# A change to a kernel

A Trainium2 kernel in raw Bass. Each change is traced through the code before it is run; then its result is given, and at the end why.

## The inputs

The reference program's inputs, by name, type and shape:

~~~text
x: float32 [8, 56, 128]
ctx_512: float32 [8, 1500, 64]
L0_attn_Wq: float32 [128, 128]
L0_attn_bq: float32 [128]
L0_attn_Wk: float32 [128, 128]
L0_attn_bk: float32 [128]
L0_attn_Wv: float32 [128, 128]
L0_attn_bv: float32 [128]
L0_attn_Wo: float32 [128, 128]
L0_attn_bo: float32 [128]
L0_xattn_ln1_g: float32 [128]
L0_xattn_ln1_b: float32 [128]
L0_xattn_ln2_g: float32 [128]
L0_xattn_ln2_b: float32 [128]
L0_xattn_a1_wq: float32 [16, 128, 32]
L0_xattn_a1_wk: float32 [16, 128, 32]
L0_xattn_a1_wv: float32 [16, 128, 32]
L0_xattn_a1_li1_w: float32 [512, 128]
L0_xattn_a1_li1_b: float32 [128]
L0_xattn_a1_lnx_g: float32 [128]
L0_xattn_a1_lnx_b: float32 [128]
L0_xattn_a1_lny_g: float32 [128]
L0_xattn_a1_lny_b: float32 [128]
L0_xattn_a1_ln3_g: float32 [128]
L0_xattn_a1_ln3_b: float32 [128]
L0_xattn_a1_li2_w: float32 [128, 512]
L0_xattn_a1_li2_b: float32 [512]
L0_xattn_a1_li3_w: float32 [512, 128]
L0_xattn_a1_li3_b: float32 [128]
L0_xattn_a2_wq: float32 [16, 128, 32]
L0_xattn_a2_wk: float32 [16, 64, 32]
L0_xattn_a2_wv: float32 [16, 64, 32]
L0_xattn_a2_li1_w: float32 [512, 128]
L0_xattn_a2_li1_b: float32 [128]
L0_xattn_a2_lnx_g: float32 [128]
L0_xattn_a2_lnx_b: float32 [128]
L0_xattn_a2_lny_g: float32 [64]
L0_xattn_a2_lny_b: float32 [64]
L0_xattn_a2_ln3_g: float32 [128]
L0_xattn_a2_ln3_b: float32 [128]
L0_xattn_a2_li2_w: float32 [128, 512]
L0_xattn_a2_li2_b: float32 [512]
L0_xattn_a2_li3_w: float32 [512, 128]
L0_xattn_a2_li3_b: float32 [128]
L0_ffn_weight: float32 [128, 128]
L0_ffn_bias: float32 [128]
L1_attn_conv_w: float32 [128, 4]
L1_attn_gate_w: float32 [128, 128]
L1_attn_gate_b: float32 [128]
L1_attn_mlp_up_w: float32 [512, 128]
L1_attn_mlp_up_b: float32 [512]
L1_attn_mlp_down_w: float32 [128, 512]
L1_attn_mlp_down_b: float32 [128]
L1_attn_state_in_w: float32 [512, 128]
L1_attn_state_out_w: float32 [128, 512]
L1_attn_state_decay_logit: float32 [4]
L1_attn_read_bits_w: float32 [18, 128]
L1_attn_write_bits_w: float32 [18, 128]
L1_attn_qkey_w: float32 [32, 128]
L1_attn_wkey_w: float32 [32, 128]
L1_attn_value_w: float32 [32, 128]
L1_attn_mem_out_w: float32 [128, 32]
L1_attn_write_gate_w: float32 [1, 128]
L1_attn_write_gate_b: float32 [1]
L1_attn_gate_long_w: float32 [1, 128]
L1_attn_gate_long_b: float32 [1]
L1_attn_gate_mem_w: float32 [1, 128]
L1_attn_gate_mem_b: float32 [1]
L1_xattn_Wq: float32 [128, 128]
L1_xattn_bq: float32 [128]
L1_xattn_Wk: float32 [64, 128]
L1_xattn_bk: float32 [128]
L1_xattn_Wv: float32 [64, 128]
L1_xattn_bv: float32 [128]
L1_xattn_Wo: float32 [128, 128]
L1_xattn_bo: float32 [128]
L1_ffn_gate_weight: float32 [8, 128]
L1_ffn_w_gate: float32 [8, 64, 128]
L1_ffn_w_up: float32 [8, 64, 128]
L1_ffn_w_down: float32 [8, 128, 64]
L1_ffn_ws_gate: float32 [128, 128]
L1_ffn_ws_up: float32 [128, 128]
L1_ffn_ws_down: float32 [128, 128]
~~~

## The kernel

This version passes the check below. Parts that the changes do not touch are left out, as marked.

~~~python
import itertools
from contextlib import ExitStack
import concourse.bass as bass
from concourse import mybir
F32 = mybir.dt.float32
BF16 = mybir.dt.bfloat16
I32 = mybir.dt.int32
ALU = mybir.AluOpType
ACT = mybir.ActivationFunctionType
X_AXIS = mybir.AxisListType.X
XY_AXES = mybir.AxisListType.XY
BATCH, SEQ, DM, CTX, CD = 8, 56, 128, 1500, 64
N = BATCH * SEQ
# ... lines 14 to 16 left out
CHUNKS, CP = 12, 125
# ... lines 18 to 21 left out
RING = 4
TOKENS = 3
# ... lines 24 to 30 left out
        self.sem, self.products, self.made = sem, products, 0
# ... lines 32 to 37 left out
def build(nc, packs, where, ctx512, out):
    with ExitStack() as ctx:
        def sb(name, shape, dt=F32):
            return ctx.enter_context(nc.sbuf_tensor(name, shape, dt))
        def sem(name):
            return ctx.enter_context(nc.semaphore(name))
        def sig(name, products):
            return Signal(sem(name), products)
        params = {p: sb("w_" + p, list(a.shape)) for p, a in packs.items() if p != "fifth"}
        params["fifth"] = params["third"][:, 0:packs["fifth"].shape[1]]
        def past_fifth():
            at = packs["fifth"].shape[1]
            for n in (128, 768, 896):
                yield params["third"][:, at:at + n].bitcast(BF16)
                at += n
            assert at <= packs["third"].shape[1], at
        wk16, key_low, q_split = past_fifth()
        q_plain = params["first"][:, 0:N // 2].bitcast(BF16)
        q_heads = params["fourth"][:, 0:HALF * (BATCH - 1)].bitcast(BF16).rearrange("p (b n) -> p b n", b=BATCH - 1)
        wk16 = wk16.rearrange("p (w n) -> p w n", w=2)
        q_split = q_split.rearrange("p (g t) -> p g t", g=4)
        def par(name, lo=0, hi=None, rows=128):
            p, at, n = where[name]
            return params[p][0:rows, at + lo:at + (n if hi is None else hi)]
        def col(name, j=0, rows=128):
            return par(name, j, j + 1, rows)
# ... lines 64 to 70 stand in the diff
        grouped = [words[:, 3072 * i:3072 * i + 3072].bitcast(BF16).rearrange("p (g t) -> p g t", g=4) for i in range(2)]
        tokmem = sb("tok", [128, TOKENS, CHUNKS * 64])
        token_rows = [tokmem[:, i, :].bitcast(BF16) for i in range(TOKENS)]
        tok = [t[0:CP].rearrange("p (c d) -> p c d", d=128) for t in token_rows]
        highmem = sb("tok_high", [CP, TOKENS, CHUNKS * 65 // 2])
        tok1 = [highmem[:, i, :].bitcast(BF16).rearrange("p (c d) -> p c d", d=65) for i in range(TOKENS)]
        ident16 = sb("ident16", [128, 128], BF16)
# ... lines 78 to 83 stand in the diff
        t2 = sb("t2", [128, NP])
        x1 = sb("x1", [128, NP])
        xa = sb("xa", [128, NP])
        xn = sb("xn", [128, NP])
        yn = sb("yn", [128, NP])
        xo = sb("xo", [128, NP])
        x2 = sb("x2", [128, NP])
        sq = sb("sq", [128, N])
        lv = sb("lv", [128, N])
        rstd = sb("rstd", [128, N])
        qT = sb("qT", [128, TILES, NP])
        kT = sb("kT", [128, TILES, NP])
        oT = sb("oT", [128, TILES, N])
        hm = kT[:, :, 0:N]
        qmem = qT[:, :, :].rearrange("p a b -> p (a b)")
        def spare(lo, shape, rows=128):
            n = shape[0] * (shape[1] if len(shape) > 1 else 1)
            v = qmem[0:rows, lo:lo + n]
            return v.rearrange("p (a b) -> p a b", b=shape[1]) if len(shape) > 1 else v
        SCRATCH = 11300
        scratch = sb("scratch", [128, SCRATCH])
        class Region:
            def __init__(self):
                self.at = 0
            def take(self, shape, dt=F32, rows=128):
# ... lines 109 to 132 left out
        CR = {}
        for i in range(2):
            CR["ya", i] = R.take([CHUNKS * 128], BF16)
            CR["yb", i] = R.take([CHUNKS * 128], BF16)
        held = R.at
        for i in range(2):
            CR["qa", i] = R.take([896], BF16)
            CR["qb", i] = R.take([896], BF16)
        CR["p"] = R.take([RING, 896])
        CR["pl"] = R.take([RING, 896], BF16)
# ... lines 143 to 145 left out
        un = kT[:, 0, 0:ROWT * CD].rearrange("p (r d) -> p r d", d=CD)
        rec = R.take([8])
        def p_high(slot):
            return CR["p"][0:CP, slot, :].bitcast(BF16).rearrange("p (n two) -> p n two", two=2)[:, :, 1]
# ... lines 150 to 155 stand in the diff
            [sem(f"ln_{n}{p}") for p in range(2)] for n in ("cen", "sq", "var", "log", "rstd"))
        own_log, own_rstd = sem("own_log"), sem("own_rstd")
        tok_ones = sem("token_ones")
        tok_scaled = sem("token_scaled")
        y_ones = sem("y_ones")
        def y_ones_set(pool):
            for i in range(2):
                nc.gpsimd.memset(CR["yb", i][64:65, :], 1.0).then_inc(y_ones, 1)
# ... lines 164 to 169 left out
        def keep_warm(n, b=2, constant=None):
            constant = par("mean").bitcast(BF16) if constant is None else constant
            for _ in range(n):
                nc.tensor.matmul(bank(b, 256), constant[:, 0:128], constant, start=True, stop=True)
        HALVES = (slice(0, N // 2), slice(N // 2, N))
# ... lines 175 to 177 left out
        LEAD = (slice(0, 2 * SEQ), slice(2 * SEQ, N))
# ... lines 179 to 220 left out
        def sq_act(act, k, p, x=None, ready=None):
# ... lines 222 to 226 left out
            nc.scalar.activation(sq[:, cols], cen(k, p) if x is None else x[:, cols], ACT.Square).then_inc(ln_sq[p], 1)
# ... lines 228 to 273 left out
        def attn0_pe(pe):
# ... lines 275 to 277 left out
            for name in "qk":
                if name == "q":
                    pe.wait_ge(loaded["first"], 16)
# ... lines 281 to 377 left out
        def context_sum(dve, g):
            dve.wait_ge(raw_loaded[g], 32)
            nc.vector.tensor_reduce(csum[:, crows(g)], raw[:, crows(g), :], X_AXIS, ALU.add).then_inc(cx_sum, 1)
        def context_center(pool, g):
# ... lines 382 to 385 left out
            nc.gpsimd.tensor_tensor(nrm[:, crows(g), :], raw[:, crows(g), :], bc(csum[:, crows(g)], CD),
                                    ALU.subtract).then_inc(cx_cen, 1)
# ... lines 388 to 396 left out
        def context_rstd(act, part):
            act.wait_ge(cx_var, 2 * part + 2)
            half = slice(48 * part, 48 * part + 48)
            nc.scalar.activation(cvar[:, half], cvar[:, half], ACT.Ln, scale=1.0 / CD,
                                 bias=col("eps", 0, CP)).then_inc(cx_log, 1)
# ... lines 402 to 494 left out
        def self_act(act):
# ... lines 496 to 500 left out
            for p in pairs:
                act.wait_ge(a1_pe.sem, a1_pe.count(f"v{p}"))
                dst, src = value_half(0, p)
                nc.scalar.activation(dst, src, ACT.Copy).then_inc(*a1_act.done(f"v{p}"))
# ... lines 505 to 514 left out
            def output_copy(p):
                act.wait_ge(a1_pe.sem, a1_pe.count(f"o{p}"))
                nc.scalar.activation(oT[:, :, 112 * p:112 * p + 112],
                                     bank(6, 448).rearrange("p (j t) -> p j t", t=112),
                                     ACT.Copy).then_inc(*a1_act.done(f"o{p}"))
# ... lines 520 to 549 left out
        def self_dve(dve):
# ... lines 551 to 554 left out
            for p in pairs:
                dve.wait_ge(a1_pe.sem, a1_pe.count(f"v{p}"))
                dst, src = value_half(1, p)
                nc.vector.tensor_copy(dst, src).then_inc(*a1_dve.done(f"v{p}"))
# ... lines 559 to 616 left out
        class Mlp:
# ... lines 618 to 690 left out
            def run_dve(self, dve, w, x):
                norm_dve(dve, self.k, xn, self.dve, "h", w + "_ln3_g", w + "_ln3_b")
                dve.wait_ge(self.dve.sem, self.dve.count("h1"))
                nc.vector.tensor_tensor(t1[:, 0:N], xo[:, 0:N], x[:, 0:N], ALU.add).then_inc(*self.dve.done("sum"))
            def residual_dve(self, dve, w, p, outer_of=None):
# ... lines 696 to 700 left out
                if outer_of is not None:
                    dve.wait_ge(self.dve.sem, self.dve.count(f"res{p}"))
                    nc.vector.tensor_tensor(t1[:, cols], t1[:, cols], outer_of[:, cols], ALU.add).then_inc(outer, 1)
# ... lines 704 to 769 left out
        FRONT = [("Q", 0), ("Q", 1)] + [("M", u) for u in range(21)] + [("A", 0), ("A", 1)]
# ... lines 771 to 785 left out
        class Cross:
# ... lines 787 to 849 left out
            def pe_unit(self, pe, u, idx, b):
# ... lines 851 to 860 left out
                if kind == "Q":
                    if b:
                        self.wait_freed(pe, idx - 2)
                    for n in range(8):
                        for half in range(2):
                            j, r = n // 2, 2 * half + n % 2
                            rows = slice(64 * half, 64 * half + 64)
# ... lines 868 to 886 left out
                elif kind == "A":
# ... lines 888 to 893 left out
                elif kind == "N":
# ... lines 895 to 907 left out
                mm.then_inc(self.aux_ready, 1)
            def wait_low(self, pe, n):
                on_pool = self.low_on_pool(n)
                count = sum(self.low_on_pool(m) == on_pool for m in range(n + 1))
# ... lines 912 to 918 stand in the diff
                    if c == 0 and b:
                        pe.wait_ge(self.mean_set, b)
                    if c == 0:
                        pe.wait_ge(self.tok1_set, 2 * b + 2)
                    high = p_high(n % RING)
                    for r in range(ROWT):
                        rows = high[:, 128 * r:128 * r + 128]
                        nc.tensor.matmul(psum[:, sums, 65 * r:65 * r + 65], rows, t1[:, c, :],
                                         start=(c == 0 and r == 0), stop=False, skip_group_check=True)
                        nc.tensor.matmul(psum[:, sums, 65 * r:65 * r + 64], rows, t[:, c, 0:64],
                                         start=False, stop=False, skip_group_check=True)
                else:
                    self.wait_low(pe, n)
                    for r in range(ROWT):
                        mm = nc.tensor.matmul(psum[:, sums, 65 * r:65 * r + 65],
                                              CR["pl"][0:CP, n % RING, 128 * r:128 * r + 128], t1[:, c, :],
                                              start=False, stop=(c == CHUNKS - 1), skip_group_check=True)
                    mm.then_inc(self.pv_done, 1)
            def front_pe(self, pe, act_done, beside):
                pe.wait_ge(act_done.sem, act_done.count("qa"))
                pe.wait_ge(key_scaled, 1)
                for k, u in enumerate(FRONT):
# ... lines 941 to 956 left out
            def run_pe(self, pe, start, projection=None):
# ... lines 958 to 985 left out
                if projection is not None:
                    done = self.index("O", 0, BATCH - 2)
                    pe.wait_ge(self.probs, CHUNKS * BATCH)
                    projection(0, [HALVES[0]], self.act_freed, self.freed_by_act(done))
                    projection(1, [slice(N // 2, N - SEQ)], self.act_freed, self.freed_by_act(done))
                if projection is None:
                    pe.wait_ge(self.probs, CHUNKS * BATCH)
# ... lines 993 to 996 left out
                for unit in self.last:
                    keep_warm(4, 2 if projection is None else 4)
                    self.pe_unit(pe, *unit)
                if projection is None:
                    keep_warm(WARM_G, 2)
            def act_unit(self, act, u, idx, b):
                kind, k = u
                B, i = self.home(idx), b % 2
                if kind == "Q":
# ... lines 1006 to 1008 left out
                    cols = slice(HALF * k, HALF * k + HALF)
                    nc.scalar.activation(CR["qa", i][0:64, cols], bank(B, HALF, 64), ACT.Copy)
                    ins = nc.scalar.activation(CR["qa", i][64:128, cols], bank(B, HALF, 64), ACT.Copy)
# ... lines 1012 to 1017 stand in the diff
                kind, k = u
                B, i = self.home(idx), b % 2
                lo, hi = (0, 512) if k == 0 else (512, 896)
                act.wait_ge(self.aux_ready, idx + 1)
                if kind == "A":
                    tile, row = self.shift_row(i)
                    nc.scalar.activation(tile[row:row + 1, lo:hi], psum[row:row + 1, B, 0:hi - lo], ACT.Copy
                                         ).then_inc(self.act_freed, 1)
                elif kind == "N":
                    if b:
                        act.wait_ge(self.aux_ready, self.index("O", 0, b - 1) + 1)
                    for odd in range(2):
# ... lines 1030 to 1032 left out
                        if self is cross1:
                            ins = nc.scalar.activation(mine, sums, ACT.Identity, bias=col("lnyb", 0, 64),
                                                       scale=col("lnyg", 0, 64))
                        else:
                            ins = nc.scalar.activation(mine, sums, ACT.Copy)
                        ins.then_inc(self.mean_turned, 1)
                else:
                    nc.scalar.activation(oT[:, :, 56 * b:56 * b + 56],
                                         psum[:, B, 0:224].rearrange("p (j t) -> p j t", t=56), ACT.Copy
                                         ).then_inc(self.act_freed, 1)
            def front_high_act(self, act):
                act.wait_ge(self.aux_ready, 1)
                nc.scalar.activation(CR["qa", 0][0:64, 0:HALF], bank(self.home(0), HALF, 64), ACT.Copy
# ... lines 1046 to 1054 stand in the diff
                    self.high_act(act, b + 1, 1)
                if c == 8 and b < BATCH - 2:
                    self.high_act(act, b + 2, 0)
                if (b, c) == (1, 4):
                    decay_act(act)
                if (b, c) == (0, 4):
# ... lines 1061 to 1066 stand in the diff
                    b, c = n // CHUNKS, n % CHUNKS
                    units = self.units_of(b, c)
                    act.wait_ge(self.scores, n + 1)
                    if n >= RING:
                        act.wait_ge(self.pv_done, n - RING + 1)
                    S = 2 + 2 * (n % 2)
                    nc.scalar.activation(CR["p"][0:CP, n % RING, :].rearrange("p (f n) -> p f n", f=2),
                                         psum[0:CP, S:S + 2, 0:HALF], ACT.Exp).then_inc(self.probs, 1)
# ... lines 1075 to 1081 left out
            def low_part(self, eng, ops, n, done):
                eng.wait_ge(self.probs, n + 1)
                if n >= RING:
                    eng.wait_ge(self.pv_done, n - RING + 1)
                ops.tensor_tensor(CR["pl"][0:CP, n % RING, :], CR["p"][0:CP, n % RING, :], p_high(n % RING),
                                  ALU.subtract).then_inc(done, 1)
            def dve_unit(self, dve, u, idx, b):
                kind, k = u
                B, i = self.home(idx), b % 2
                if kind == "Q":
                    dve.wait_ge(self.q_high, 2 * (b - 1) + k + 1)
                    cols = slice(HALF * k, HALF * k + HALF)
                    nc.vector.tensor_tensor(CR["qb", i][0:64, cols], bank(B, HALF, 64), CR["qa", i][0:64, cols],
                                            ALU.subtract).then_inc(self.aux_freed, 1)
# ... lines 1096 to 1103 left out
            def mean(self, dve, b):
                sums = psum[:, 6, 0:65 * ROWT].rearrange("p (r d) -> p r d", d=65)
                dve.wait_ge(self.pv_done, CHUNKS * (b + 1))
# ... lines 1107 to 1111 left out
            def front_low_dve(self, dve, k):
                dve.wait_ge(self.front_act, 1)
                cols = slice(HALF * k, HALF * k + HALF)
                nc.vector.tensor_tensor(CR["qb", 0][0:64, cols], bank(self.home(k), HALF, 64), CR["qa", 0][0:64, cols],
                                        ALU.subtract).then_inc(self.front_low, 1)
# ... lines 1117 to 1137 left out
            def run_dve(self, dve, projected=None):
# ... lines 1139 to 1152 left out
                self.mean(dve, BATCH - 1)
                if projected is not None:
                    projected()
            def scale_tokens(self, pool, b, k):
                at = slice(CHUNKS * b + 6 * k, CHUNKS * b + 6 * k + 6)
                nc.gpsimd.tensor_tensor(nrm[:, at, :], nrm[:, at, :], bc(crstd[:, at], CD), ALU.mult
                                        ).then_inc(tok_scaled, 1)
            def split_tokens(self, pool, b, k):
                i, lot = b % TOKENS, slice(6 * k, 6 * k + 6)
                at = slice(CHUNKS * b + 6 * k, CHUNKS * b + 6 * k + 6)
                src = self.src[:, at, :]
                if self is cross1:
                    self.scale_tokens(pool, b, k)
# ... lines 1166 to 1178 stand in the diff
                nc.gpsimd.tensor_tensor(tok[i][:, lot, 0:64], self.src[:, CHUNKS * b + 6 * k:CHUNKS * b + 6 * k + 6, :],
                                        tok[i][:, lot, 64:128], ALU.subtract).then_inc(self.tok_set, 1)
            def run_pool(self, pool):
                for n in range(CHUNKS * BATCH):
# ... lines 1183 to 1192 stand in the diff
                        pool.wait_ge(cx_rstd, 2)
                    self.split_tokens(pool, b + 2, int(c > 1))
            def turn_tokens(self, sp, b):
                sp.wait_ge(self.tok_set, 2 * b + 2)
                if b >= 2:
                    sp.wait_ge(self.scores, CHUNKS * (b - 1))
                sp.dma_start_transpose(chunks_of(CR["ya", b % 2]), token_rows[b % TOKENS]
                                       ).then_inc(self.ya_in, 16)
                sp.wait_ge(self.ya_in, 16 * (b + 1))
                sp.dma_start(CR["yb", b % 2][0:64, :], CR["ya", b % 2][64:128, :]).then_inc(self.yb_in, 16)
            def total_units(self):
                return self.freed_by_act(len(self.order) - 1)
        class KeyCross(Cross):
            units_last, second_high = (), (2, 3)
            def __init__(self, tag, src, wv):
                super().__init__(tag, src, None, wv)
                self.key_high, self.q_block, self.q_max, self.q_pool = (
# ... lines 1210 to 1221 stand in the diff
                    if b == 0 and c < 2:
                        lots += [[("K", 0)], [("K", 1)]] if c == 0 else [[("K", 2)]]
                    if b and c == 3:
                        lots += [[]] * (1 - len(lots)) + [[("N", 0)]]
                    if b and c == 5:
                        lots += [[("O", 0)]]
                    if b < BATCH - 2 and c in (9, 10):
                        lots += [[]] * (2 - len(lots)) + ([[("K", 0)]] if c == 9 else [[("K", 1)], [("K", 2)]])
                return at
            def owner(self, kind, b, c):
                return b - 1 if kind in "NO" else b + 2 if kind == "K" and c >= 8 else b + 1
            def slot(self, h):
# ... lines 1234 to 1247 stand in the diff
                return list(itertools.chain(*self.steps[b][c]))
            def home(self, idx):
                kind, k = self.order[idx][0]
                if idx >= len(self.front):
                    return SIDE[idx % 3]
                return (4, 5, 6)[k] if kind == "K" else (0, 6, 4)[(idx - 3) % 3]
            def shift_row(self, i):
                return CR["qa", i], 96
            def block_queries(self, i):
                return CR["qa", i]
            def plain_queries(self, b):
                return q_heads[:, b - 1, :] if b else CR["qb", 0]
            def keys_high(self, i):
                return CR["yb", i]
            def keys_done(self, b):
                return self.freed(self.index("K", 2, b))
            def pe_unit(self, pe, u, idx, b):
# ... lines 1265 to 1271 left out
                elif idx >= 6:
# ... lines 1273 to 1278 left out
                    nc.tensor.matmul(bank(B), wk16[:, 0, :], CR["ya", i][:, cols], start=True, stop=False)
                    mm = nc.tensor.matmul(bank(B), wk16[:, 1, :], CR["ya", i][:, cols], start=False, stop=True)
                else:
                    if b == 0:
                        keep_warm(3 if k else 8, 5)
                    if k == 0:
                        pe.wait_ge(self.q_pool if b else self.q_max, max(b, 1))
# ... lines 1286 to 1311 left out
            def act_unit(self, act, u, idx, b):
                kind, k = u
                if kind != "K":
# ... lines 1315 to 1321 left out
            def blocks_act(self, act, b, heads):
                act.wait_ge(q_low, 1 if b < 2 else 2)
                for h in heads:
                    blocks = self.block_queries(b % 2)[0:96, :].rearrange("p (g h t) -> p g h t", g=4, h=4)
                    ins = nc.scalar.activation(blocks[:, :, h, :], q_split[0:96, :, 56 * b:56 * b + 56], ACT.Identity,
                                               bias=0.0, scale=col("x_mask", h, 96))
# ... lines 1328 to 1336 stand in the diff
                    self.blocks_act(act, b + 1, (c - 4,))
            def dve_unit(self, dve, u, idx, b):
                kind, k = u
                if kind != "K":
# ... lines 1341 to 1345 left out
                cols = slice(512 * k, 512 * k + 512)
                nc.vector.scalar_tensor_tensor(key_low[:, cols], bank(self.home(idx)), col("x_bk"),
                                               self.keys_high(b % 2)[:, cols], ALU.add, ALU.subtract
                                               ).then_inc(self.aux_freed, 1)
            def plain_by(self, eng, ops, b, done):
                eng.wait_ge(q_high, 1 if b < 2 else 2)
                ops.tensor_tensor(self.plain_queries(b).rearrange("p (h t) -> p h t", h=HEADS),
                                  q_plain[:, 56 * b:56 * b + 56].unsqueeze(1).to_broadcast([128, HEADS, SEQ]),
                                  par("x_heads").bitcast(BF16).rearrange("p (h t) -> p h t", h=HEADS), ALU.mult
                                  ).then_inc(done, 1)
            def front_dve_run(self, dve, beside):
                for k in range(2):
                    self.dve_unit(dve, ("K", k), k, 0)
                self.plain_by(dve, nc.vector, 0, self.q_max)
                self.dve_unit(dve, ("K", 2), 2, 0)
                for k, u in enumerate(self.front[3:]):
                    for step in beside.get(u, ()):
                        step()
                    if not self.on_act(u):
                        self.dve_unit(dve, u, k + 3, 0)
# ... lines 1366 to 1375 stand in the diff
                if b >= 2:
                    sp.wait_ge(self.scores, CHUNKS * (b - 1))
                for g in range(4):
                    for lot, part in enumerate((self.keys_high(b % 2), key_low, self.keys_high(b % 2))):
                        sp.dma_start(grouped[b % 2][32 * lot:32 * lot + 32, g, :], part[32 * g:32 * g + 32, :]
# ... lines 1381 to 1388 left out
        cross1 = Cross("cross1", nrm, "a2_wk", "a2_wv")
        cross2 = KeyCross("cross2", raw, "x_wv")
        REST = (3, 1, 7, 3)
# ... lines 1392 to 1405 left out
        def lead_queries_act(act, scale, s, done):
            act.wait_ge(s.sem, s.count("qa1"))
            nc.scalar.activation(qT[:, 0:4, LEAD[0]], bank(4, 448).rearrange("p (j t) -> p j t", t=112),
                                 ACT.Copy, scale=scale).then_inc(*done.done("qa"))
# ... lines 1410 to 1437 left out
        def grouped_act(act, p):
            for g in range(4):
                act.wait_ge(q3.sem, q3.count(f"qb{g}" if p else "qa1"))
                src = bank(REST[g], width(LEAD[1])) if p else psum[:, 3, 112 * g:112 * g + 112]
                ins = nc.scalar.activation(qT[:, g, LEAD[p]], src, ACT.Identity, bias=bqs[:, g:g + 1], scale=Q_SCALE)
# ... lines 1443 to 1448 left out
            nc.scalar.activation(q_split[0:96, :, LEAD[p]], qT[0:96, 0:4, LEAD[p]], ACT.Copy
                                 ).then_inc(*q3_act.done("qb3" if p else "qa"))
        def low_queries_pool(pool, p):
            pool.wait_ge(q3_act.sem, q3_act.count("qb3" if p else "qa"))
            nc.gpsimd.tensor_tensor(q_split[64:96, :, LEAD[p]], qT[64:96, 0:4, LEAD[p]], q_split[64:96, :, LEAD[p]],
                                    ALU.subtract).then_inc(q_low, 1)
            pool.wait_ge(q_low, p + 1)
        def key_weights_pool(pool):
# ... lines 1457 to 1460 left out
            pool.wait_ge(key_weights_split, 2)
            nc.gpsimd.tensor_tensor(wk16[64:128, 1, :], par("x_wk")[64:128, :], wk16[64:128, 0, :], ALU.subtract
                                    ).then_inc(key_weights_split, 1)
            pool.wait_ge(key_weights_split, 3)
# ... lines 1465 to 1470 stand in the diff
                pool.wait_ge(group_ones, i + 1)
        fp6_pe = sig("fp6_pe", ["wt", "xt", "xq0", "xq1", "out0", "out1"])
        fp6_dve = sig("fp6_dve", ["w", "x", "sum0", "sum1"])
        fp6_act = sig("fp6_act", ["wt", "xq0", "xq1"])
        wq6 = sb("wq6", [128, DM])
        wT6 = sb("wT6", [128, DM])
        f6 = [spare(512 * n, [4, DM]) for n in range(3)]
        am6 = sb("am6", [128, 3, 16])
        def quantize(dve, src, dst, rows, blocks, room):
            t, c, y = (room[k][0:rows, 0:32 * blocks].rearrange("p (a b) -> p a b", b=32) for k in range(3))
            am, scl, inv = (am6[0:rows, k, 0:blocks] for k in range(3))
            link(dve, nc.vector.tensor_reduce(am, src, X_AXIS, ALU.max, apply_absolute_value=True))
            link(dve, nc.vector.tensor_scalar(scl, am, 1.0 / FP6_MAX, 1e-30, ALU.mult, ALU.max))
            link(dve, nc.vector.reciprocal(inv, scl))
            link(dve, nc.vector.tensor_tensor(t, src, bc(inv, 32), ALU.mult))
# ... lines 1486 to 1489 left out
            link(dve, nc.vector.tensor_tensor(t, y, t, ALU.subtract))
# ... lines 1491 to 1501 left out
        def fp6_weights_act(act):
            act.wait_ge(fp6_pe.sem, fp6_pe.count("wt"))
            nc.scalar.activation(wT6[:, :], bank(7, 128), ACT.Copy).then_inc(*fp6_act.done("wt"))
# ... lines 1505 to 1521 left out
        def fp6_act_run(act):
            for p, cols in enumerate(HALVES):
                act.wait_ge(fp6_pe.sem, fp6_pe.count(f"xq{p}"))
                nc.scalar.activation(t2[:, cols], bank((3, 6)[p], 224), ACT.Copy).then_inc(*fp6_act.done(f"xq{p}"))
# ... lines 1526 to 1542 left out
        R.at = held
# ... lines 1544 to 1576 left out
        def mem_pool_early(pool):
            pool.wait_ge(cross1.act_freed, cross1.total_units())
# ... lines 1579 to 1582 left out
        def mem_act_early(act):
            tables("sigmoid_and_others")
            act.wait_ge(loaded["fourth"], 16 * PIECES)
        def decay_act(act):
            act.wait_ge(loaded["fourth"], 16 * PIECES)
# ... lines 1588 to 1592 left out
        def mem_pe_run(pe):
            pe.wait_ge(loaded["fourth"], 16 * PIECES)
# ... lines 1595 to 1603 left out
            mm.then_inc(*m_pe.done("tok"))
            pe.wait_ge(m_dve.sem, m_dve.count("bits"))
            for b, n in ((5, "a"), (6, "b"), (4, "c"), (3, "r")):
                rows = slice(64, 128) if n == "r" else slice(0, 64)
# ... lines 1608 to 1613 left out
            for b, l, r in ((3, fa, fb), (5, fc, fr)):
                for h in range(2):
                    for g in range(4):
                        rows, cols = slice(32 * h, 32 * h + 8), slice(112 * g, 112 * g + 112)
# ... lines 1618 to 1663 left out
        def mem_act_run(act):
# ... lines 1665 to 1668 left out
            for b, n, f in ((5, "a", fa), (6, "b", fb)):
                act.wait_ge(m_pe.sem, m_pe.count("f" + n))
                nc.scalar.activation(f[0:64], bank(b, N, 64), ACT.Copy).then_inc(*m_act.done("f" + n))
            act.wait_ge(m_pe.sem, m_pe.count("tok"))
            nc.scalar.activation(tk[0:112], psum[0:112, 7, 0:388].rearrange("p (g c) -> p g c", c=97),
                                 ACT.Copy).then_inc(*m_act.done("tok"))
# ... lines 1675 to 1683 left out
            act.wait_ge(m_act.sem, m_act.count("tok"))
# ... lines 1685 to 1700 left out
            nc.scalar.activation(readT[0:32, 0:N], bank(7, N, 32), ACT.Copy).then_inc(*m_act.done("turn"))
# ... lines 1702 to 1707 left out
        def mem_pool_run(pool):
# ... lines 1709 to 1721 left out
            for part in range(2):
                for a in range(2):
                    out_ = kv[0:112, :, 64 * part + 32 * a:64 * part + 32 * a + 32].rearrange(
                        "p (h g) c -> p h g c", h=2)
                    src = t3[:, :, 32 + 32 * part:64 + 32 * part].unsqueeze(1).to_broadcast([112, 2, 4, 32])
# ... lines 1727 to 1729 left out
        def mem_dve_run(dve):
            dve.wait_ge(loaded["fourth"], 16 * PIECES)
# ... lines 1732 to 1761 left out
            nc.vector.scalar_tensor_tensor(flat(el), two_banks(3), 5.0, wide("later"), ALU.is_gt, ALU.mult
                                           ).then_inc(*m_dve.done("el"))
# ... lines 1764 to 1833 left out
            for p, cols in enumerate(HALVES):
                dve.wait_ge(m_pe.sem, m_pe.count(f"mem{p}"))
                link(dve, nc.vector.tensor_tensor(xo[:, cols], psum[:, 1 + p, cols], gmem[:, cols], ALU.mult))
                nc.vector.tensor_tensor(xo[:, cols], xo[:, cols], t1[:, cols], ALU.add).then_inc(*m_dve.done(f"y{p}"))
# ... lines 1838 to 1894 left out
        def moe_act(act):
# ... lines 1896 to 1902 left out
            for j in range(4):
                if j == 2:
                    act.wait_ge(e_pe.sem, e_pe.count("turn"))
                    nc.scalar.activation(combT, bank(1, N, 8), ACT.Copy).then_inc(*e_act.done("turn"))
# ... lines 1907 to 1909 left out
        def moe_dve(dve):
# ... lines 1911 to 1939 left out
            for p, cols in enumerate(HALVES):
                dve.wait_ge(e_pe.sem, e_pe.count(f"out{p}"))
                nc.vector.tensor_tensor(t1[:, cols], psum[:, MOE_OUT[p], cols], x2[:, cols], ALU.add
# ... lines 1943 to 1945 left out
        x_bias = sb("x_bias", [128, 1])
# ... lines 1947 to 1952 left out
        def _(sp):
            def in_pieces(p):
                n = packs[p].shape[1]
                for k in range(PIECES):
                    cols = slice(n * k // PIECES, n * (k + 1) // PIECES)
                    sp.dma_start(params[p][:, cols], packs[p][:, cols]).then_inc(loaded[p], 16)
            for p in ("first", "second"):
                sp.dma_start(params[p][:, :], packs[p]).then_inc(loaded[p], 16)
            for g in range(PAIRS):
                dst = raw[:, crows(g), :].rearrange("p (b c) d -> p b (c d)", b=2)
                src = ctx512[2 * g:2 * g + 2].rearrange("b (p c) d -> p b (c d)", c=CHUNKS)
                if g:
                    sp.wait_ge(a0_dve.sem, a0_dve.count(f"s{g-1}"))
# ... lines 1966 to 1971 stand in the diff
            cross1.turn_tokens(sp, 0)
            cross1.turn_tokens(sp, 1)
            sp.wait_ge(mlp1.dve.sem, mlp1.dve.count("res1"))
            in_pieces("fourth")
            for b in range(2, BATCH):
                cross1.turn_tokens(sp, b)
            sp.wait_ge(mlp2.dve.sem, mlp2.dve.count("res1"))
            in_pieces("fifth")
            cross2.turn_tokens(sp, 0)
            cross2.turn_tokens(sp, 1)
            for b in range(BATCH):
                if b == 1:
                    cross2.turn_tokens(sp, 2)
                cross2.group_keys(sp, b)
                if 1 < b < BATCH - 1:
                    cross2.turn_tokens(sp, b + 1)
            for p, cols in enumerate(HALVES):
                sp.wait_ge(*both(ln_c, "x6")[p])
                sp.dma_start(out[:, cols], t2[:, cols]).then_inc(stored, 16)
            sp.wait_ge(stored, 32)
        @block.gpsimd
        def _(pool):
# ... lines 1994 to 1999 left out
            for i in range(TOKENS):
                pool.wait_ge(tok_ones, 2 * i + 1)
                nc.gpsimd.memset(token_rows[i][96:128, :], 0.0).then_inc(tok_ones, 1)
                pool.wait_ge(tok_ones, 2 * i + 2)
                nc.gpsimd.memset(tok1[i][:, :, 64:65], 1.0).then_inc(tok_ones, 1)
            pool.wait_ge(tok_ones, 2 * TOKENS + 1)
# ... lines 2006 to 2014 left out
            for k in range(2):
                cross1.split_tokens(pool, 0, k)
            pool.wait_ge(cross1.tok_set, 2)
# ... lines 2018 to 2020 left out
            for k in range(2):
                cross1.split_tokens(pool, 1, k)
            cross1.run_pool(pool)
# ... lines 2024 to 2026 left out
            cross2.split_tokens(pool, 0, 0)
            pool.wait_ge(cross2.tok_set, 1)
            carry_pool(pool)
            pool.wait_ge(fp6_dve.sem, fp6_dve.count("sum1"))
            cross2.split_tokens(pool, 0, 1)
            pool.wait_ge(cross2.tok_set, 2)
# ... lines 2033 to 2036 left out
            cross2.split_tokens(pool, 1, 0)
            pool.wait_ge(ln_c.sem, ln_c.count("yr"))
            pool.wait_ge(cross2.tok_set, 3)
# ... lines 2040 to 2053 stand in the diff
        @block.scalar
        def _(act):
            tables(LN_EXP)
            attn0_act(act)
# ... lines 2058 to 2072 left out
            cross1.front_high_act(act)
            for k in range(2):
                cross1.high_act(act, 0, k)
# ... lines 2076 to 2117 left out
        def _(dve):
# ... lines 2119 to 2150 left out
            nc.vector.tensor_tensor(t1[:, 0:N], xo[:, 0:N], x2[:, 0:N], ALU.add).then_inc(*ln_c.done("yr"))
# ... lines 2152 to 2173 left out
        def _(pe):
# ... lines 2175 to 2220 left out
            pe.wait_ge(cross2.act_freed, cross2.total_units())
# ... lines 2222 to 2301 left out
def _packs(i):
# ... lines 2303 to 2306 left out
    def rows(v, n=128):
        return np.tile(np.asarray(v).reshape(1, -1), (n, 1))
# ... lines 2309 to 2315 left out
    first = {
# ... lines 2317 to 2351 left out
    A = "L1_attn_"
    fourth = {
# ... lines 2354 to 2365 left out
    for at, n in ((0, "write"), (64, "read")):
# ... lines 2367 to 2369 left out
        fourth[n] = c[n]
# ... lines 2371 to 2395 left out
    out, where = {}, {}
    for p, pack in (("first", first), ("second", second), ("third", third), ("fourth", fourth), ("fifth", fifth)):
        at, cols = 0, []
# ... lines 2399 to 2405 left out
def kernel(**inputs):
# ... lines 2407 to 2411 left out
    packed, where = _packs(inputs)
    nc = _bacc.Bacc("TRN2", target_bir_lowering=False, num_devices=1)
    arrays, aps = {}, {}
    for name, a in list(packed.items()) + [("ctx", _np.ascontiguousarray(inputs["ctx_512"]))]:
        arrays[name + "_dram"] = a
        aps[name] = nc.dram_tensor(name + "_dram", a.shape, _mybir.dt.from_np(a.dtype), kind="ExternalInput").ap()
    out = nc.dram_tensor("out_dram", (DM, N), F32, kind="ExternalOutput").ap()
    ctx512 = aps.pop("ctx")
# ... lines 2420 to 2423 left out
~~~

## The check

Each version is built for the chip and then run in the instruction-level simulator with its race detector on. The run must end, and the outputs must be finite and agree with the reference within bounds. A version can fail by a data race, a semaphore race, a deadlock, NaN or inf, wrong values, a read of memory that it has not written, or a refusal by the build. The simulator fills memory that was never written with NaN and refuses most reads of bytes that still belong to an earlier tile.

## Change 1, to the kernel above

~~~diff
--- before.py
+++ after.py
@@ -64,7 +64,8 @@
         psum = ctx.enter_context(nc.psum_tensor("psum", [128, 8, 512], F32))
         def bank(b, n=512, rows=128):
             return psum[0:rows, b, 0:n]
-        raw = sb("raw", [CP, BATCH * CHUNKS, CD])
+        rawmem = sb("raw", [128, BATCH * CHUNKS, CD])
+        raw = rawmem[0:CP]
         normed = sb("nrm", [128, BATCH * CHUNKS, CD])
         nrm = normed[0:CP]
         words = normed[:, :, :].rearrange("p a b -> p (a b)")
@@ -78,6 +79,11 @@
         csum = sb("csum", [CP, 96])
         cvar = sb("cvar", [CP, 96])
         crstd = sb("crstd", [CP, 96])
+        def slot_rows(b):
+            if b < 4:
+                return params["first"][:, N + 768 * (b - 2):N + 768 * (b - 1)].bitcast(BF16)
+            return rawmem[:, CHUNKS * (b - 2):CHUNKS * (b - 1), :].rearrange("p a b -> p (a b)").bitcast(BF16)
+        LOTS = [(b, k) for b in range(2, BATCH) for k in range(2)]
         csq = params["first"][0:CP, N:N + 24 * CD].rearrange("p (a b) -> p a b", b=CD)
         xT = par("x")
         t1 = sb("t1", [128, NP])
@@ -150,6 +156,20 @@
         def chunks_of(ap):
             return ap.rearrange("p (c t) -> p c t", t=128)
         loaded = {p: sem("loaded_" + p) for p in packs}
+        raw_pad, raw_high, raw_set = sem("raw_pad"), sem("raw_high"), sem("raw_set")
+        def raw_lot(j):
+            b, k = LOTS[j]
+            split = slot_rows(b)[0:CP].rearrange("p (c d) -> p c d", d=128)[:, 6 * k:6 * k + 6, :]
+            return raw[:, CHUNKS * b + 6 * k:CHUNKS * b + 6 * k + 6, :], split[:, :, 0:64], split[:, :, 64:128]
+        def raw_high_act(act, j):
+            src, low, high = raw_lot(j)
+            if j >= 4:
+                act.wait_ge(raw_set, j - 3)
+            nc.scalar.activation(high, src, ACT.Copy).then_inc(raw_high, 1)
+        def raw_low_pool(pool, j):
+            src, low, high = raw_lot(j)
+            pool.wait_ge(raw_high, j + 1)
+            nc.gpsimd.tensor_tensor(low, src, high, ALU.subtract).then_inc(raw_set, 1)
         raw_loaded = [sem(f"raw_loaded{g}") for g in range(PAIRS)]
         stored = sem("stored")
         ln_cen, ln_sq, ln_var, ln_log, ln_rstd = (
@@ -912,7 +932,7 @@
                 pe.wait_ge(self.low_pool if on_pool else self.low_dve, count)
             def pv(self, pe, n, half):
                 b, c = n // CHUNKS, n % CHUNKS
-                t, t1 = tok[b % TOKENS], tok1[b % TOKENS]
+                t, t1 = self.tokens(b), tok1[b % TOKENS]
                 sums = 6
                 if half == 0:
                     pe.wait_ge(self.probs, n + 1)
@@ -1012,6 +1032,10 @@
                     ins.then_inc(self.q_high, 1)
                 elif self.on_act(u):
                     self.copy_act(act, u, idx, b)
+            def rows(self, b):
+                return token_rows[b % TOKENS]
+            def tokens(self, b):
+                return self.rows(b)[0:CP].rearrange("p (c d) -> p c d", d=128)
             def shift_row(self, i):
                 return CR["qb", i], 64
             def copy_act(self, act, u, idx, b):
@@ -1046,9 +1070,13 @@
                                      ).then_inc(self.front_act, 1)
             def high_act(self, act, b, k):
                 lot = slice(6 * k, 6 * k + 6)
-                act.wait_ge(self.tok_high, 2 * b + k + 1)
+                if self is cross1 or b < 2:
+                    act.wait_ge(self.tok_high, 2 * b + k + 1)
+                else:
+                    act.wait_ge(raw_high, len(LOTS))
+                    act.wait_ge(self.pv_done, CHUNKS * (b - 2))
                 act.wait_ge(tok_ones, 2 * TOKENS + 1)
-                nc.scalar.activation(tok1[b % TOKENS][:, lot, 0:64], tok[b % TOKENS][:, lot, 64:128], ACT.Copy
+                nc.scalar.activation(tok1[b % TOKENS][:, lot, 0:64], self.tokens(b)[:, lot, 64:128], ACT.Copy
                                      ).then_inc(self.tok1_set, 1)
             def beside_act(self, act, b, c):
                 if c == 7 and 0 < b < BATCH - 1:
@@ -1061,6 +1089,8 @@
                     context_square(act, 3)
                 if (b, c) == (0, 9):
                     context_rstd(act, 1)
+                if b >= 6 and c % 2 == 0:
+                    raw_high_act(act, 6 * (b - 6) + c // 2)
             second_high = (0, 1)
             def run_act(self, act):
                 for n in range(CHUNKS * BATCH):
@@ -1166,13 +1196,6 @@
                     pool.wait_ge(tok_scaled, 2 * b + k + 1)
                 nc.gpsimd.tensor_copy(tok[i][:, lot, 64:128], src).then_inc(self.tok_high, 1)
                 self.low_tokens(pool, b, k)
-            def high_tokens(self, act, b, k):
-                at = slice(CHUNKS * b + 6 * k, CHUNKS * b + 6 * k + 6)
-                act.wait_ge(self.pv_done, CHUNKS * (b - 2))
-                if self is cross1:
-                    act.wait_ge(tok_scaled, 2 * b + k + 1)
-                nc.scalar.activation(tok[b % TOKENS][:, 6 * k:6 * k + 6, 64:128], self.src[:, at, :], ACT.Copy
-                                     ).then_inc(self.tok_high, 1)
             def low_tokens(self, pool, b, k):
                 i, lot = b % TOKENS, slice(6 * k, 6 * k + 6)
                 pool.wait_ge(self.tok_high, 2 * b + k + 1)
@@ -1183,10 +1206,12 @@
                     b, c = n // CHUNKS, n % CHUNKS
                     if self.low_on_pool(n):
                         self.low_part(pool, nc.gpsimd, n, self.low_pool)
-                    if b < BATCH - 2:
-                        self.tokens_pool(pool, b, c)
+                    self.tokens_pool(pool, b, c)
             def tokens_pool(self, pool, b, c):
-                if c in (1, CHUNKS - 1):
+                if b >= 6:
+                    if c % 2 == 0:
+                        raw_low_pool(pool, 6 * (b - 6) + c // 2)
+                elif c in (1, CHUNKS - 1):
                     if b:
                         pool.wait_ge(self.pv_done, CHUNKS * b)
                     if b == 2:
@@ -1210,12 +1235,12 @@
                     sem(f"{tag}_{n}") for n in ("key_high", "q_block", "q_max", "q_max_pool"))
                 self.turned, self.key_in = ([sem(f"{tag}_{n}{i}") for i in range(2)] for n in ("turned", "key_in"))
             def plan(self):
-                return [("K", k) for k in range(3)] + FRONT[2:], (3, 4)
+                return [("K", k) for k in range(3)] + FRONT[2:], (3,)
             def place(self, b):
                 at = [[] for _ in range(CHUNKS)]
                 if b < BATCH - 1:
                     left = [("M", u) for u in range(21)]
-                    for c, n in enumerate((2, 1, 3, 1, 0, 2, 3, 3, 3, 2, 1) if b else (0, 0, 1, 3, 3, 3, 3, 2, 2, 2, 2)):
+                    for c, n in enumerate((2, 1, 2, 1, 2, 2, 2, 3, 3, 2, 1) if b else (0, 0, 1, 3, 3, 3, 3, 2, 2, 2, 2)):
                         at[c] += [[left.pop(0)] for _ in range(n)]
                     at[11] += [[], [("A", 0)], [("A", 1)]]
                 for c, lots in enumerate(at):
@@ -1234,14 +1259,13 @@
                 return h
             def low_on_pool(self, n):
                 if n < CHUNKS:
-                    return n not in (1, 2)
+                    return n != 1
                 return super().low_on_pool(n)
             def tokens_pool(self, pool, b, c):
                 if b < 2 and c == 8:
                     self.plain_by(pool, nc.gpsimd, 6 + b, self.q_pool)
-                if b and c == 3:
-                    for k in range(2):
-                        self.low_tokens(pool, b + 2, k)
+            def rows(self, b):
+                return token_rows[b] if b < 2 else slot_rows(b)
             def keys_grouped(self, b):
                 return self.key_in[b % 2], 16 * 12 * (b // 2 + 1)
             def units_of(self, b, c):
@@ -1328,9 +1352,6 @@
                     if h == 3:
                         ins.then_inc(self.q_block, 1)
             def beside_act(self, act, b, c):
-                if b and c == 2 and b < BATCH - 2:
-                    for k in range(2):
-                        self.high_tokens(act, b + 2, k)
                 if c in (7, 8) and b < BATCH - 2:
                     self.high_act(act, b + 2, c - 7)
                 if 4 <= c < 8 and b < BATCH - 1:
@@ -1366,10 +1387,13 @@
             def beside_dve(self, dve, b, c):
                 pass
             def turn_tokens(self, sp, b):
-                sp.wait_ge(self.tok_set, 2 * b + 2)
-                if b >= 2:
+                if b < 2:
+                    sp.wait_ge(self.tok_set, 2 * b + 2)
+                else:
+                    sp.wait_ge(raw_set, len(LOTS))
+                    sp.wait_ge(raw_pad, 16)
                     sp.wait_ge(self.key_high, 3 * (b - 1))
-                sp.dma_start_transpose(chunks_of(CR["ya", b % 2]), token_rows[b % TOKENS]
+                sp.dma_start_transpose(chunks_of(CR["ya", b % 2]), self.rows(b)
                                        ).then_inc(self.turned[b % 2], 16)
             def group_keys(self, sp, b):
                 sp.wait_ge(self.aux_freed, self.keys_done(b))
@@ -1465,6 +1489,7 @@
         ONES = 1.0 + 16256.0 / 2 ** 23
         def group_ones_pool(pool):
             pool.wait_ge(cross1.tok_set, 2 * BATCH)
+            pool.wait_ge(raw_set, len(LOTS))
             pool.wait_ge(cross1.low_pool, sum(cross1.low_on_pool(n) for n in range(CHUNKS * BATCH)))
             for i in range(2):
                 nc.gpsimd.memset(words[96:97, 3072 * i:3072 * i + 3072], ONES).then_inc(group_ones, 1)
@@ -1966,6 +1991,8 @@
                 for rows in (slice(0, EVEN), slice(EVEN, CP)):
                     sp.dma_start(dst[rows], src[rows]).then_inc(raw_loaded[g], 16)
             sp.wait_ge(a0_dve.sem, a0_dve.count(f"s{PAIRS-1}"))
+            sp.dma_start(rawmem[CP:128, 2 * CHUNKS:6 * CHUNKS, :].rearrange("p a b -> p (a b)"),
+                         ctx512[0, 0:12 * CHUNKS, :].rearrange("(p c) d -> p (c d)", c=4 * CHUNKS)).then_inc(raw_pad, 16)
             in_pieces("third")
             sp.wait_ge(a1_act.sem, a1_act.count(f"o{PAIRS-1}"))
             sp.wait_ge(tok_ones, 2 * TOKENS + 1)
@@ -2040,14 +2067,9 @@
             pool.wait_ge(outer, 4)
             cross2.split_tokens(pool, 1, 1)
             pool.wait_ge(cross2.tok_set, 4)
-            cross2.split_tokens(pool, 2, 0)
-            pool.wait_ge(cross2.tok_set, 5)
             low_queries_pool(pool, 0)
-            cross2.plain_by(pool, nc.gpsimd, 1, cross2.q_pool)
-            cross2.split_tokens(pool, 2, 1)
-            for b in range(2, 6):
+            for b in range(1, 6):
                 cross2.plain_by(pool, nc.gpsimd, b, cross2.q_pool)
-            pool.wait_ge(cross2.tok_set, 6)
             pool.wait_ge(cross2.q_pool, 5)
             low_queries_pool(pool, 1)
             cross2.run_pool(pool)
~~~

### Trace

1. Hunks in order.
 - `raw` becomes rows 0:125 of `rawmem` [128,96,64].
 - `slot_rows` and `LOTS` map batches 2..7 onto `params["first"]` and `rawmem`.
 - `raw_pad`, `raw_high`, `raw_set`, `raw_high_act` and `raw_low_pool` are new.
 - `pv` and `high_act` read `self.tokens(b)`.
 - ACT and Pool run raw lots in cross1 at b >= 6.
 - `high_tokens` is removed.
 - KeyCross: `plan` gives (3,), `place` has new counts, `low_on_pool` is `n != 1`, `tokens_pool` drops its low pass, and `rows` is new.
 - `turn_tokens` has new waits.
 - `group_ones_pool` gains a wait.
 - SP gains the pad DMA.
 - The Pool prologue of cross2 drops batch 2.

2. Sizes. N = 448. Batch 2 takes `first` columns 448:1216 and batch 3 takes 1216:1984. Each is 768 fp32 = 1536 bf16 = 12 chunks of 128. `csq` is columns 448 to 1984 exactly, so the width exists. For b = 4..7, `rawmem` chunks 12(b-2) to 12(b-1) are 24:36, 36:48, 48:60 and 60:72. One chunk is 64 fp32, which is 128 bf16. `rawmem` costs 24576 bytes per partition, as before, so space does not grow.

3. Do the in-place writes destroy unread sources? Lot j = 4 is (4,0). It writes raw chunks 24..29, the source of lot 0, (2,0). `act.wait_ge(raw_set, j - 3)` asks for 1, and Pool increments it only after reading lot 0's source. Lot 8, (6,0), writes chunks 48..53, the source of lot 4, and waits for 5. Lot 11, (7,1), writes 66..71, the source of lot 7, and waits for 8. ACT's own earlier read of that source precedes Pool's subtraction through `raw_high`. Batches 0 and 1 (chunks 0:24) are never overwritten, and cross2 still splits them. The index distance is exact.

4. Loop trips. At (6,0) `6*(b-6)+c//2` is 0, at (6,10) it is 5, at (7,0) 6 and at (7,10) 11. That makes 12 lots, `len(LOTS)`. Removing `if b < BATCH - 2` lets Pool reach b = 6 and 7. In Cross, b >= 6 enters the raw branch, so `split_tokens(8)` is never called. In KeyCross the override acts only for b < 2 and c = 8.

5. Can ACT and Pool block each other? ACT at (6,8) needs lot 0 from Pool at (6,0). Pool's lot 0 needs `raw_high` 1, issued by ACT at (6,0), plus whatever `low_part` work precedes it, which depends on older probs and `pv_done`. ACT's `raw_set` waits point eight chunks back and Pool's `raw_high` waits point to the same chunk, so no cycle forms. This relies on `beside_act` being called for every n. That call is in left-out lines.

6. Is `first[448:1984]` free at lot 0? `csq` belongs to the context variance. ACT passed `act.wait_ge(cx_var, 2 * part + 2)` with part 1 at (0,9), so four reductions had completed. `q_plain` uses columns 0:224 only. Raw's other readers are `context_sum` and `context_center`, and the variance chain comes after them. Any further use in unseen lines is not judged.

7. Pad rows. The transpose reads all 128 partitions. For b >= 4, rows 125..127 come from the new DMA. The destination is [3, 48*64 = 3072]. The source is 144 context rows grouped by 48, also [3,3072]. SP waits for `raw_pad` 16. Those rows are disjoint from `raw`. For b = 2 and 3, the pad rows of `first` were written by its load. No byte is unwritten.

8. Are those pad values harmless? Formerly the pad was zero from `memset(token_rows[i][96:128, :], 0.0)`. Now fp32 words are read as pairs of bf16, and a low half can have any exponent, NaN included. The transpose puts them at columns 125..127 of each chunk. The key matmul contracts partitions, so bad values stay in their own key columns. In scores those columns become partitions 125..127, while Exp reads `psum[0:CP, ...]` and PV uses `[0:CP]`. The open place is any reduction over key columns. The 21 M units match 7 query groups by 3 banks, and their reduction is in left-out lines. `XY_AXES` is defined, which suits a reduction over chunks with t cut to CP, but no printed line proves that. This stays the main risk.

9. Transpose rules. The Trainium skill's DMA page asks for a 2-byte dtype, partitions in multiples of 16 and 32-byte alignment. The dtype is bf16 and there are 128 partitions. The offsets in `first` are 1792 and 4864 bytes, both multiples of 32. In `rawmem` they are multiples of 3072, and the destination `ya` is unchanged. All transposes are on SP, so there is one stream.

10. `turn_tokens` for b = 2 waits `raw_set` 12, `raw_pad` 16 and `key_high` 3. The last means the keys of batch 0 are done, so `ya[0]` is free. For b = 7 it is 18, which is batch 5 done. Every cross2 slot is complete before use.

11. Who orders PE's read of `t[:, c, 0:64]`, written by Pool? The scores of batch b need the keys, which come through the transpose and `key_in`, after SP's `raw_set` wait. `tok1` comes from ACT's high halves, and PE waits `tok1_set` 2b+2. `high_act` waits `pv_done` 12(b-2), which frees slot b%3 from batch b-3. At b = 2 it asks 0, and tok1 slot 2 was last used by cross1's batch 5, before ACT reached cross2.

12. Removed waits. `cross2.tok_set` now ends at 4. Printed waits ask at most 4, since SP's `2*b+2` is used only for b < 2. `low_tokens` for b >= 2 is gone along with its producer, `high_tokens`. Batch 2 is no longer split by Pool. `plain_by` runs b = 1..5, giving `q_pool` 5 as waited.

13. `group_ones_pool` writes `words`, which is the nrm memory, so raw slots are untouched. Its added wait for 12 is met by Pool's own earlier lots.

14. Schedule numbers. New M counts: 2+1+2+1+2+2+2+3+3+2+1 = 21, all popped. `wait_low` counts through `low_on_pool`, so moving n = 2 to Pool carries over on the PE side. `plan`'s second value is consumed in left-out lines, and `total_units` and `freed` derive from the order.

15. Operands. ACT copies fp32 SBUF to bf16. Pool subtracts two SBUF inputs into bf16. Neither touches PSUM. Pool's lot reads rows 0:125, each core on its own partitions, and there is an explicit semaphore.

16. Weighing. No printed line gives a race, a starved wait or an unwritten read. The riskiest new access is lot j >= 4 overwriting raw, closed by `act.wait_ge(raw_set, j - 3)`. The remaining doubt is non-finite pad columns reaching the unseen M reduction, which would show as NaN. The forecast is that the version passes.

Verdict before the run: it passes the check (chance of passing: 73 in 100).

### Result

The version produced NaN or inf.

~~~text
NonfiniteError: w_first has 1 nan elements, 0.0005086263020833333%
~~~

## Trying a fix

Step 8 saw that fp32 pad words read as bf16 pairs can be NaN, but looked for harm in a later reduction. The message names `w_first`: 1 of 196608 elements, which is 128 × 1536, one `slot_rows` view of batch 2 or 3. ACT and Pool write only rows 0:125 of it. Rows 125:128 still hold packed fp32 words, and one 16-bit half decodes as NaN. The read at fault is likely `sp.dma_start_transpose` with `self.rows(b)`, set off by the new `slot_rows`. The `rawmem` pad, copied from `ctx512`, has the same slip. A repair must supply finite pads for both memories. Rows 125:128 of `tokmem` are already zero, and a DMA can start at partition 125 without touching the split rows.

~~~diff
--- before.py
+++ after.py
@@ -1392,5 +1392,5 @@
                 else:
                     sp.wait_ge(raw_set, len(LOTS))
-                    sp.wait_ge(raw_pad, 16)
+                    sp.wait_ge(raw_pad, 48)
                     sp.wait_ge(self.key_high, 3 * (b - 1))
                 sp.dma_start_transpose(chunks_of(CR["ya", b % 2]), self.rows(b)
@@ -1992,6 +1992,4 @@
                     sp.dma_start(dst[rows], src[rows]).then_inc(raw_loaded[g], 16)
             sp.wait_ge(a0_dve.sem, a0_dve.count(f"s{PAIRS-1}"))
-            sp.dma_start(rawmem[CP:128, 2 * CHUNKS:6 * CHUNKS, :].rearrange("p a b -> p (a b)"),
-                         ctx512[0, 0:12 * CHUNKS, :].rearrange("(p c) d -> p (c d)", c=4 * CHUNKS)).then_inc(raw_pad, 16)
             in_pieces("third")
             sp.wait_ge(a1_act.sem, a1_act.count(f"o{PAIRS-1}"))
@@ -2003,4 +2001,9 @@
             for b in range(2, BATCH):
                 cross1.turn_tokens(sp, b)
+            sp.wait_ge(cx_var, 4)
+            for pad in (params["first"][CP:128, N:N + 24 * CD],
+                        rawmem[CP:128, 2 * CHUNKS:4 * CHUNKS, :].rearrange("p a b -> p (a b)"),
+                        rawmem[CP:128, 4 * CHUNKS:6 * CHUNKS, :].rearrange("p a b -> p (a b)")):
+                sp.dma_start(pad, tokmem[CP:128, 0:2, :].rearrange("p a b -> p (a b)")).then_inc(raw_pad, 16)
             sp.wait_ge(mlp2.dve.sem, mlp2.dve.count("res1"))
             in_pieces("fifth")
~~~

Three DMAs of [3, 1536] zeros cover every pad row of the six slots, and `raw_pad` 48 counts all of them before batch 2 is turned. SP has already waited for the `tok_ones` memsets. `cx_var` 4 places the write to `first` after the `csq` work, which itself overwrote the dead weights. The risks are a weight reader of rows 125:128 in left-out lines, and a later fault in cross2 that the NaN hid. Passing is likely. Chance of passing: 80 in 100.

The patched version passed the check.

The run confirms the cure for `first`: zeros replace the pad words and the NaN is gone. The `rawmem` pad is mended in the same patch, but no run tested that part alone, and the patched version was not run on a chip. The pad DMAs now wait for cross1's last turn and for `cx_var` 4; the removed DMA to `rawmem` waited for neither. `csq` covers rows 0:125 only; that the weights in rows 125:128 of `first` are dead rests on left-out lines.

## Why change 1 failed

The rule comes from the message and the stated check: the source that `dma_start_transpose` reads must be finite as the dtype it is read in. Words finite as fp32 need not be finite as bf16. Before the change, `memset(token_rows[i][96:128, :], 0.0)` kept rows 125 to 127 zero in every slot that the transpose read. Harm on a chip is unclear: the NaN would travel to a pad key column, printed reads of probabilities stop at `CP`, and the M reduction is not printed.

The trace in hindsight. Step 7 closed batches 2 and 3 with "the pad rows of `first` were written by its load. No byte is unwritten." That answers whether the bytes exist, not what they mean as bf16. Step 8 then stated the hazard, "a low half can have any exponent, NaN included", but asked only whether the value reaches a result. Its sentence "The open place is any reduction over key columns" is the false one, and the forecast in step 16 rests on it. The check lists NaN or inf as a failure of its own, so the transpose's own input was the place to test.

The arithmetic was available. Three rows of 768 words give 2304 low halves per slot in `first`, and one exponent pattern in 256 is non-finite. Arbitrary low halves would then yield about nine per slot, and words that bf16 holds exactly would yield none. The values are not printed; the message counts one NaN. The new `rows` bypasses the zeroed token slots for b >= 2; the patched version copies their zero rows into the new slots. Step 16 ranked the overwrite of raw, closed by `raw_set`, as the riskiest access, though it kept the pad columns as its remaining doubt.

To carry over. When an operand is moved onto memory last filled as another dtype, check that every row the instruction reads, pad rows included, holds values that are finite in the dtype it is read in. A finite fp32 word can hold a NaN in its low half when it is read as bf16.
